# A change to a kernel

A Trainium2 kernel in raw Bass. Each change is traced through the code before it is run; then its result is given, and at the end why.

## The inputs

The reference program's inputs, by name, type and shape:

~~~text
dense_ctx: float32 [2048, 16]
ids: int32 [2048, 32]
tbl_0: float32 [1000, 128]
tbl_1: float32 [12500, 128]
tbl_2: float32 [1000, 128]
tbl_3: float32 [1000, 128]
tbl_4: float32 [1250, 128]
tbl_5: float32 [12500, 128]
tbl_6: float32 [125000, 128]
tbl_7: float32 [1000, 128]
tbl_8: float32 [1250, 128]
tbl_9: float32 [12500, 128]
tbl_10: float32 [1000, 128]
tbl_11: float32 [1000, 128]
tbl_12: float32 [1250, 128]
tbl_13: float32 [1000, 128]
tbl_14: float32 [12500, 128]
tbl_15: float32 [12500, 128]
tbl_16: float32 [1000, 128]
tbl_17: float32 [1000, 128]
tbl_18: float32 [12500, 128]
tbl_19: float32 [1000, 128]
tbl_20: float32 [1000, 128]
tbl_21: float32 [1000, 128]
tbl_22: float32 [1000, 128]
tbl_23: float32 [1000, 128]
tbl_24: float32 [1000, 128]
tbl_25: float32 [12500, 128]
tbl_26: float32 [12500, 128]
tbl_27: float32 [12500, 128]
tbl_28: float32 [1000, 128]
tbl_29: float32 [1000, 128]
tbl_30: float32 [1000, 128]
tbl_31: float32 [1000, 128]
W_top1: float32 [512, 512]
b_top1: float32 [512]
W_top2: float32 [512, 256]
b_top2: float32 [256]
W_top3: float32 [256, 1]
~~~

## The kernel

This version passes the check below.

~~~python
from contextlib import ExitStack
import concourse.bass as bass
from concourse import mybir
F32 = mybir.dt.float32
F32R = mybir.dt.float32r
I32 = mybir.dt.int32
ALU = mybir.AluOpType
ACT = mybir.ActivationFunctionType
P = 128
N_FEAT = 32
N_DENSE = 16
HALF = N_FEAT // 2
N_SEL = 12
SEL_ROWS = 1000
SEL_K = 8
SEL_P = SEL_ROWS // SEL_K
SEL_P16 = SEL_P // 16 * 16
K_HALF = SEL_K // 2
N_GATH = N_FEAT - N_SEL
CHUNK = 4
CHUNKS = [(c, min(CHUNK, N_GATH - c)) for c in range(0, N_GATH, CHUNK)]
NC = len(CHUNKS)
PAIR = 2 * P
UNITS = N_SEL // 2
UNIT_SLOTS = 3
RAW_SLOTS = 4
def feature_slots(shapes):
    small = [f for f in range(N_FEAT) if shapes[f][0] == SEL_ROWS]
    selected = small[:N_SEL]
    return selected, [f for f in range(N_FEAT) if f not in selected]
def weight_rows(slots):
    def pair(a, b):
        i, j = sorted((slots[a], slots[b]))
        return i * N_FEAT - i * (i + 1) // 2 + j - i - 1
    n_pairs = N_FEAT * (N_FEAT - 1) // 2
    rows = []
    for g in [8 * k + e + 2 * j for k in range(2) for e in range(2) for j in range(4)]:
        for f in range(N_FEAT):
            h = f - HALF
            if f < HALF:
                rows.append(pair(f, g + HALF))
            elif h < g:
                rows.append(pair(f, g + HALF))
            elif h > g:
                rows.append(pair(g, h))
            else:
                rows.append(n_pairs + g)
    return rows
def dlrm_tower(nc, dense, ids, ids_selected, tables_selected, tables_gathered,
               w1, b1, w2, b2, w3, identity, row_numbers, upper_mask, out):
    n_samples = ids.shape[0]
    n_tiles = n_samples // P
    n_pairs = n_tiles // 2
    last = n_pairs - 1
    h1_n, h2_n = w2.shape
    K1, K2, K3 = w1.shape[0] // P, h1_n // P, h2_n // P
    assert n_pairs >= 3 and (K1, K2, K3) == (4, 4, 2) and NC == 5 and UNITS == 6 and n_pairs >= 4
    with ExitStack() as ctx:
        def sb(name, shape, dt=F32):
            return ctx.enter_context(nc.sbuf_tensor(name, shape, dt))
        def psum(name, shape, dt=F32):
            return ctx.enter_context(nc.psum_tensor(name, shape, dt))
        def sem(name):
            return ctx.enter_context(nc.semaphore(name))
        rows_T = sb("rows_T", [P, 2, P, N_FEAT])
        table_hi = sb("table_hi", [P, N_SEL, SEL_K, P], F32R)
        table_lo = sb("table_lo", [P, N_SEL, SEL_K, P], F32R)
        gathered = sb("gathered", [P, 2, N_GATH, P])
        onehot = sb("onehot", [P, 2, K_HALF, 2, PAIR], F32R)
        id_rows = sb("id_rows", [P, UNIT_SLOTS, 2, PAIR], I32)
        tile_ids = sb("tile_ids", [P, n_tiles, N_GATH], I32)
        dense_sb = sb("dense_sb", [P, n_tiles, 2, N_DENSE])
        ident = sb("ident", [P, P])
        row_no = sb("row_no", [P, SEL_K])
        dense_now = sb("dense_now", [P, 2, N_DENSE])
        upper = sb("upper", [P, HALF // 2, HALF], I32)
        diagonal = sb("diagonal", [P, HALF // 2, HALF])
        pairs = sb("pairs", [P, 2, 2, HALF, N_FEAT])
        w1_sb = sb("w1_sb", [P, K1, h1_n])
        w2_sb = sb("w2_sb", [P, K2, h2_n])
        w3_sb = sb("w3_sb", [P, K3])
        b1_sb = sb("b1_sb", [P, K2])
        b2_sb = sb("b2_sb", [P, K3])
        x0 = sb("x0", [P, K1, PAIR])
        x1 = sb("x1", [P, K2, PAIR])
        x2 = sb("x2", [P, K3, PAIR])
        y_sb = sb("y_sb", [1, PAIR])
        raw_slots = [pairs[:, 0, :, :, :].rearrange("p h g f -> p (h g f)"),
                     pairs[:, 1, :, :, :].rearrange("p h g f -> p (h g f)"),
                     x0[:, :, :].rearrange("p k s -> p (k s)"),
                     x1[:, :, :].rearrange("p k s -> p (k s)")]
        def raw(f):
            return raw_slots[f % RAW_SLOTS]
        sel_ps = psum("sel_ps", [P, 2, 2, PAIR])
        gram_ps = psum("gram_ps", [P, 4 * 16 * N_FEAT])
        work_ps = psum("work_ps", [P, 2, CHUNK, P])
        chunk_bank = [0, 1, 0, 0, 1, 1, 1, 1, 1, 1]
        pairs_bank = [1, 0]
        def layer_ps(bank, n):
            return work_ps[:, bank, 2 * n:2 * n + 2, :].rearrange("p a s -> p (a s)")
        def blocks():
            return gram_ps[:, :].rearrange("p (s q g e) -> p q g e s", q=4, g=HALF, e=2)
        row_no_in = sem("row_no_in")
        ident_in = sem("ident_in")
        consts_in = sem("consts_in")
        weights_in = sem("weights_in")
        table_in = [sem(f"table_in{f}") for f in range(N_SEL)]
        id_row_in = [sem(f"id_row_in{s}") for s in range(UNIT_SLOTS)]
        first_ids_in = sem("first_ids_in")
        tile_ids_in = sem("tile_ids_in")
        chunk_in = [[sem(f"chunk_in{b}_{c}") for c in range(NC)] for b in range(2)]
        hi_ready = sem("hi_ready")
        table_ready = sem("table_ready")
        onehot_ready = sem("onehot_ready")
        onehot_used = sem("onehot_used")
        sel_moved = sem("sel_moved")
        chunk_turned = sem("chunk_turned")
        chunk_moved = sem("chunk_moved")
        gram_done = sem("gram_done")
        gram_read = sem("gram_read")
        pairs_merged = sem("pairs_merged")
        pairs_ready = sem("pairs_ready")
        x0_done = sem("x0_done")
        x0_ready = sem("x0_ready")
        x1_done = sem("x1_done")
        x1_ready = sem("x1_ready")
        x2_done = sem("x2_done")
        x2_ready = sem("x2_ready")
        y_done = sem("y_done")
        y_ready = sem("y_ready")
        out_stored = sem("out_stored")
        def at(i, o, per_pair, more=0):
            return i * per_pair + (o * per_pair + more)
        def known_first(i, o):
            return isinstance(i, int) and i + o == 0
        block = ctx.enter_context(nc.Block())
        @block.sync
        def _(sp):
            def load_id_rows(i, o, u):
                slot = u % UNIT_SLOTS
                if u >= UNIT_SLOTS:
                    sp.wait_ge(onehot_ready, at(i, o, 2 * UNITS, 2 * (u - UNIT_SLOTS + 1)))
                elif not known_first(i, o):
                    sp.wait_ge(onehot_ready, at(i, o - 1, 2 * UNITS, 2 * (u + UNITS - UNIT_SLOTS + 1)))
                rows = ids_selected[2 * u:2 * u + 2, bass.ds(at(i, o, PAIR), PAIR)]
                sp.dma_start(id_rows[:, slot, :, :], rows.unsqueeze(0).broadcast_to([P, 2, PAIR])
                             ).then_inc(id_row_in[slot], 16)
            def load_table(f):
                if f >= RAW_SLOTS:
                    sp.wait_ge(table_ready, f - RAW_SLOTS + 1)
                sp.dma_start(raw(f)[0:SEL_P16, :], tables_selected[f, 0:SEL_P16, :]).then_inc(table_in[f], 16)
                sp.dma_start(raw(f)[SEL_P16:SEL_P, :], tables_selected[f, SEL_P16:SEL_P, :]
                             ).then_inc(table_in[f], 16)
            sp.dma_start(row_no[:, :], row_numbers).then_inc(row_no_in, 16)
            load_id_rows(0, 0, 0)
            load_table(0)
            load_table(1)
            load_id_rows(0, 0, 1)
            load_table(2)
            sp.dma_start(ident[:, :], identity).then_inc(ident_in, 16)
            load_table(3)
            for u in range(2, UNITS):
                load_id_rows(0, 0, u)
                load_table(2 * u)
                load_table(2 * u + 1)
            for q in range(4):
                for e in range(2):
                    part = slice(32 * q + 16 * e, 32 * q + 16 * e + 16)
                    sp.dma_start(upper[part, :, :], upper_mask[0:16, e::2, :]).then_inc(consts_in, 16)
                    sp.dma_start(diagonal[part, :, :], identity[e:HALF:2, 0:HALF].unsqueeze(0).broadcast_to(
                        [16, HALF // 2, HALF])).then_inc(consts_in, 16)
                    sp.dma_start(dense_sb[part, :, :, :].rearrange("s t h k -> s (t h) k"),
                                 dense.rearrange("(t s q) k -> q s t k", s=16, q=4)[q]).then_inc(consts_in, 16)
            for src, dst in ((w1.rearrange("(k p) n -> p k n", p=P), w1_sb[:, :, :]),
                             (w2.rearrange("(k p) n -> p k n", p=P), w2_sb[:, :, :]),
                             (w3, w3_sb[:, :]), (b1, b1_sb[:, :]), (b2, b2_sb[:, :])):
                sp.dma_start(dst, src).then_inc(weights_in, 16)
            with sp.Fori(0, n_pairs - 1) as i:
                for u in range(UNITS):
                    load_id_rows(i, 1, u)
            sp.wait_ge(out_stored, n_pairs * 16)
        @block.gpsimd
        def _(pool):
            for p in range(n_pairs):
                for t in range(2):
                    if p == 0 and t == 0:
                        pool.wait_ge(first_ids_in, 16)
                    elif p == 0:
                        pool.wait_ge(tile_ids_in, 16)
                    for c, (first, n) in enumerate(CHUNKS):
                        if p > 0:
                            pool.wait_ge(chunk_turned, 2 * NC * (p - 1) + NC * t + c + 1)
                        pool.nop(nofuse=True)
                        for g in range(first, first + n):
                            slot_id = tile_ids[:, 2 * p + t, g:g + 1]
                            nc.gpsimd.indirect_dma_start(
                                gathered[:, t, g, :], None, tables_gathered[g],
                                bass.IndirectOffsetOnAxis(ap=slot_id, axis=0)).then_inc(chunk_in[t][c], 16)
        @block.tensor
        def _(pe):
            def turn(i, o, cc):
                t, c = divmod(cc, NC)
                first, n = CHUNKS[c]
                pe.wait_ge(chunk_in[t][c], at(i, o, 16 * n, 16 * n))
                if cc == 1 and not known_first(i, o):
                    pe.wait_ge(sel_moved, at(i, o, UNITS, 1))
                elif cc == 4 and known_first(i, o):
                    pe.wait_ge(chunk_moved, 2)
                elif cc == 4:
                    pe.wait_ge(x0_ready, at(i, o - 1, 2, 1))
                elif cc >= 2:
                    pe.wait_ge(chunk_moved, at(i, o, 2 * NC, 1 if cc == 2 else cc))
                for g in range(n):
                    last_op = nc.tensor.transpose(work_ps[:, chunk_bank[cc], g, :], gathered[:, t, first + g, :],
                                                  ident[:, :])
                last_op.then_inc(chunk_turned, 1)
            def select(i, o, u):
                for h in range(2):
                    pe.wait_ge(onehot_ready, at(i, o, 2 * UNITS, 2 * u + h + 1))
                    if h == 0 and u >= 2:
                        pe.wait_ge(sel_moved, at(i, o, UNITS, u - 1))
                    elif h == 0 and not known_first(i, o):
                        pe.wait_ge(sel_moved, at(i, o - 1, UNITS, UNITS + u - 1))
                    for e in range(2):
                        for kk in range(K_HALF):
                            k = h * K_HALF + kk
                            for part in (table_hi, table_lo):
                                last_op = nc.tensor.matmul(sel_ps[:, u % 2, e, :], part[0:SEL_P, 2 * u + e, k, :],
                                                           onehot[0:SEL_P, h, kk, e, :],
                                                           start=(e == 0 and k == 0 and part is table_hi),
                                                           stop=(e == 1 and k == SEL_K - 1 and part is table_lo))
                    last_op.then_inc(onehot_used, 1)
            def gram(i, o, t, h):
                if h == 0:
                    pe.wait_ge(chunk_moved, at(i, o, 2 * NC, NC * (t + 1)))
                if t == 0 and h == 0:
                    pe.wait_ge(sel_moved, at(i, o, UNITS, UNITS))
                if not (known_first(i, o) and t == 0 and h == 0):
                    pe.wait_ge(gram_read, at(i, o, 4, 2 * t + h))
                for s in range(P // 8):
                    first = P // 2 * h + 4 * s
                    rows = rows_T[:, t, first:first + 4, :].rearrange("p a g -> p (a g)")
                    last_op = nc.tensor.matmul(gram_ps[:, P * s:P * s + P], rows, rows, start=True, stop=True)
                last_op.then_inc(gram_done, 1)
            def turn_pairs(i, o, t, bank):
                pe.wait_ge(pairs_ready, at(i, o, 2, t + 1))
                for k in range(2):
                    for h in range(2):
                        g = HALF // 2 + 4 * k
                        last_op = nc.tensor.transpose(
                            work_ps[:, bank, 2 * k + h, :],
                            pairs[:, t, h, g:g + 4, :].rearrange("p g f -> p (g f)"), ident[:, :])
                last_op.then_inc(x0_done, 1)
            def layer3(i, o):
                pe.wait_ge(x2_ready, at(i, o, 1, 1))
                for k in range(K3):
                    last_op = nc.tensor.matmul(layer_ps(1, 0)[0:1, :], w3_sb[:, k:k + 1], x2[:, k, :],
                                               start=(k == 0), stop=(k == K3 - 1))
                last_op.then_inc(y_done, 1)
            def layer1(i, o, m):
                for n in range(2):
                    for k in range(K1):
                        first = (2 * m + n) * P
                        last_op = nc.tensor.matmul(layer_ps(0, n), w1_sb[:, k, first:first + P],
                                                   x0[:, k, :], start=(k == 0), stop=(k == K1 - 1))
                last_op.then_inc(x1_done, 1)
            def layer2(i, o):
                pe.wait_ge(x1_ready, at(i, o, 2, 2))
                for n in range(K3):
                    for k in range(K2):
                        last_op = nc.tensor.matmul(layer_ps(0, n), w2_sb[:, k, n * P:(n + 1) * P],
                                                   x1[:, k, :], start=(k == 0), stop=(k == K2 - 1))
                last_op.then_inc(x2_done, 1)
            def to_first_gram(i, o):
                turn(i, o, 0)
                turn(i, o, 1)
                select(i, o, 2)
                turn(i, o, 2)
                pe.wait_ge(chunk_moved, at(i, o, 2 * NC, 2))
                turn_pairs(i, o - 1, 0, pairs_bank[0])
                select(i, o, 3)
                turn(i, o, 3)
                select(i, o, 4)
                turn(i, o, 4)
                pe.wait_ge(chunk_moved, at(i, o, 2 * NC, 4))
                turn_pairs(i, o - 1, 1, pairs_bank[1])
                select(i, o, 5)
                turn(i, o, 5)
                pe.wait_ge(x0_ready, at(i, o - 1, 2, 2))
                layer1(i, o - 1, 0)
                turn(i, o, 6)
                gram(i, o, 0, 0)
                turn(i, o, 7)
                pe.wait_ge(x1_ready, at(i, o - 1, 2, 1))
                layer1(i, o - 1, 1)
                gram(i, o, 0, 1)
                turn(i, o, 8)
            for u in range(UNITS):
                pe.wait_ge(table_ready, 2 * u + 2)
                select(0, 0, u)
                if u == 1:
                    pe.wait_ge(ident_in, 16)
                for cc in ((), (0,), (1, 2), (3, 4), (5,), (6, 7))[u]:
                    turn(0, 0, cc)
            turn(0, 0, 8)
            gram(0, 0, 0, 0)
            select(0, 1, 0)
            gram(0, 0, 0, 1)
            turn(0, 0, 9)
            gram(0, 0, 1, 0)
            select(0, 1, 1)
            gram(0, 0, 1, 1)
            pe.wait_ge(weights_in, 80)
            with pe.Fori(0, n_pairs - 2) as i:
                to_first_gram(i, 1)
                select(i, 2, 0)
                turn(i, 1, 9)
                layer2(i, 0)
                gram(i, 1, 1, 0)
                select(i, 2, 1)
                layer3(i, 0)
                gram(i, 1, 1, 1)
            def layer1_tile(t):
                for n in range(K2):
                    for k in range(K1):
                        last_op = nc.tensor.matmul(work_ps[:, t, n, :], w1_sb[:, k, n * P:(n + 1) * P],
                                                   x0[:, k, t * P:(t + 1) * P],
                                                   start=(k == 0), stop=(k == K1 - 1))
                last_op.then_inc(x1_done, 1)
            def layer2_tile(t):
                pe.wait_ge(x1_ready, 2 * last + t + 1)
                for n in range(K3):
                    for k in range(K2):
                        last_op = nc.tensor.matmul(work_ps[:, t, n, :], w2_sb[:, k, n * P:(n + 1) * P],
                                                   x1[:, k, t * P:(t + 1) * P],
                                                   start=(k == 0), stop=(k == K2 - 1))
                last_op.then_inc(x2_done, 1)
            def layer3_tile(t):
                pe.wait_ge(x2_ready, last + t + 1)
                for k in range(K3):
                    last_op = nc.tensor.matmul(work_ps[0:1, t, K3, :], w3_sb[:, k:k + 1],
                                               x2[:, k, t * P:(t + 1) * P],
                                               start=(k == 0), stop=(k == K3 - 1))
                last_op.then_inc(y_done, 1)
            to_first_gram(0, last)
            turn(0, last, 9)
            layer2(0, last - 1)
            gram(0, last, 1, 0)
            layer3(0, last - 1)
            turn_pairs(0, last, 0, 0)
            gram(0, last, 1, 1)
            pe.wait_ge(x0_ready, 2 * last + 1)
            layer1_tile(0)
            pe.wait_ge(y_ready, last)
            turn_pairs(0, last, 1, 1)
            pe.wait_ge(x0_ready, 2 * last + 2)
            layer1_tile(1)
            layer2_tile(0)
            layer2_tile(1)
            layer3_tile(0)
            layer3_tile(1)
        @block.scalar
        def _(act):
            def move_chunk(i, o, cc):
                t, c = divmod(cc, NC)
                first, n = CHUNKS[c]
                act.wait_ge(chunk_turned, at(i, o, 2 * NC, cc + 1))
                nc.scalar.activation(
                    rows_T[:, t, :, N_SEL + first:N_SEL + first + n],
                    work_ps[:, chunk_bank[cc], 0:n, :].rearrange("p f s -> p s f"), ACT.Copy).then_inc(chunk_moved, 1)
            def move_unit(i, o, u):
                if u == 0 and not known_first(i, o):
                    act.wait_ge(gram_done, at(i, o, 4))
                act.wait_ge(onehot_used, at(i, o, 2 * UNITS, 2 * u + 2))
                nc.scalar.activation(rows_T[:, :, :, 2 * u:2 * u + 2].rearrange("p t s e -> p (t s) e"),
                                     sel_ps[:, u % 2, :, :].rearrange("p e s -> p s e"), ACT.Copy
                                     ).then_inc(sel_moved, 1)
            def move_x0(i, o, t, bank):
                act.wait_ge(x0_done, at(i, o, 2, t + 1))
                for e in range(2):
                    last_op = nc.scalar.activation(
                        x0[:, e::2, t * P:(t + 1) * P].rearrange("p k (r s) -> p k r s", s=16),
                        work_ps[:, bank, :, :].rearrange("p (k h) (q e s) -> p k h q e s", k=2, q=4, e=2)[
                            :, :, :, :, e, :].rearrange("p k h q s -> p k (h q) s"), ACT.Copy)
                last_op.then_inc(x0_ready, 1)
            def move_x1(i, o, m):
                act.wait_ge(x1_done, at(i, o, 2, m + 1))
                for n in range(2 * m, 2 * m + 2):
                    last_op = nc.scalar.activation(x1[:, n, :], layer_ps(0, n % 2), ACT.Relu,
                                                   bias=b1_sb[:, n:n + 1])
                last_op.then_inc(x1_ready, 1)
            def move_x2(i, o):
                act.wait_ge(x2_done, at(i, o, 1, 1))
                for n in range(K3):
                    last_op = nc.scalar.activation(x2[:, n, :], layer_ps(0, n), ACT.Relu,
                                                   bias=b2_sb[:, n:n + 1])
                last_op.then_inc(x2_ready, 1)
            def move_y(i, o):
                act.wait_ge(y_done, at(i, o, 1, 1))
                if not known_first(i, o):
                    act.wait_ge(out_stored, at(i, o, 16))
                nc.scalar.activation(y_sb[:, :].rearrange("p (r s q) -> p r q s", q=4, s=16),
                                     layer_ps(1, 0)[0:1, :].rearrange("p (r q s) -> p r q s", q=4, s=16),
                                     ACT.Copy).then_inc(y_ready, 1)
                act.wait_ge(y_ready, at(i, o, 1, 1))
                act.dma_start(out[:, bass.ds(at(i, o, PAIR), PAIR)], y_sb[:, :]).then_inc(out_stored, 16)
            def step(i, o):
                move_chunk(i, o, 0)
                move_chunk(i, o, 1)
                move_unit(i, o, 2)
                move_chunk(i, o, 2)
                move_x0(i, o - 1, 0, pairs_bank[0])
                move_unit(i, o, 3)
                move_chunk(i, o, 3)
                move_unit(i, o, 4)
                move_chunk(i, o, 4)
                move_x0(i, o - 1, 1, pairs_bank[1])
                move_unit(i, o, 5)
                move_chunk(i, o, 5)
                move_x1(i, o - 1, 0)
                move_chunk(i, o, 6)
                move_chunk(i, o, 7)
                move_x1(i, o - 1, 1)
                move_chunk(i, o, 8)
                move_chunk(i, o, 9)
                move_x2(i, o - 1)
            def step_and_next(i, o):
                step(i, o)
                move_y(i, o - 1)
                move_unit(i, o + 1, 0)
                move_unit(i, o + 1, 1)
            act.dma_start(tile_ids[:, 0, :], ids[0:P, :]).then_inc(first_ids_in, 16)
            act.dma_start(tile_ids[:, 1:, :], ids[P:, :].rearrange("(t p) g -> p t g", p=P)
                          ).then_inc(tile_ids_in, 16)
            def split_table(f):
                act.wait_ge(table_in[f], 32)
                nc.scalar.activation(table_hi[0:SEL_P, f, :, :].rearrange("p k d -> p (k d)"),
                                     raw(f)[0:SEL_P, :], ACT.Copy).then_inc(hi_ready, 1)
            split_table(0)
            split_table(1)
            for u in range(UNITS):
                if u + 1 < UNITS:
                    split_table(2 * u + 2)
                    split_table(2 * u + 3)
                move_unit(0, 0, u)
                for cc in ((), (0,), (1, 2), (3, 4), (5,), (6, 7))[u]:
                    move_chunk(0, 0, cc)
            move_chunk(0, 0, 8)
            move_chunk(0, 0, 9)
            move_unit(0, 1, 0)
            move_unit(0, 1, 1)
            act.wait_ge(weights_in, 80)
            step_and_next(0, 1)
            with act.Fori(0, n_pairs - 3) as i:
                step_and_next(i, 2)
            step(0, last)
            def move_x1_tile(t):
                act.wait_ge(x1_done, 2 * last + t + 1)
                for n in range(K2):
                    last_op = nc.scalar.activation(x1[:, n, t * P:(t + 1) * P], work_ps[:, t, n, :],
                                                   ACT.Relu, bias=b1_sb[:, n:n + 1])
                last_op.then_inc(x1_ready, 1)
            def move_x2_tile(t):
                act.wait_ge(x2_done, last + t + 1)
                for n in range(K3):
                    last_op = nc.scalar.activation(x2[:, n, t * P:(t + 1) * P], work_ps[:, t, n, :],
                                                   ACT.Relu, bias=b2_sb[:, n:n + 1])
                last_op.then_inc(x2_ready, 1)
            def move_y_tile(t):
                act.wait_ge(y_done, last + t + 1)
                if t == 0:
                    act.wait_ge(out_stored, 16 * last)
                nc.scalar.activation(
                    y_sb[:, t * P:(t + 1) * P].rearrange("p (r s q) -> p r q s", q=4, s=16),
                    work_ps[0:1, t, K3, :].rearrange("p (r q s) -> p r q s", q=4, s=16), ACT.Copy
                ).then_inc(y_ready, 1)
            move_y(0, last - 1)
            move_x0(0, last, 0, 0)
            move_x0(0, last, 1, 1)
            move_x1_tile(0)
            move_x1_tile(1)
            move_x2_tile(0)
            move_x2_tile(1)
            move_y_tile(0)
            move_y_tile(1)
            act.wait_ge(y_ready, last + 2)
            act.dma_start(out[:, last * PAIR:n_samples], y_sb[:, :]).then_inc(out_stored, 16)
        @block.vector
        def _(dve):
            def compare(i, o, u):
                slot = u % UNIT_SLOTS
                dve.wait_ge(id_row_in[slot], at(i, o, 16 * UNITS // UNIT_SLOTS, 16 * (u // UNIT_SLOTS + 1)))
                for h in range(2):
                    if not (known_first(i, o) and u == 0):
                        dve.wait_ge(onehot_used, at(i, o, 2 * UNITS, 2 * u + h - 1))
                    for kk in range(K_HALF):
                        k = h * K_HALF + kk
                        last_op = nc.vector.tensor_scalar(onehot[:, h, kk, :, :].rearrange("p e s -> p (e s)"),
                                                          id_rows[:, slot, :, :].rearrange("p e s -> p (e s)"),
                                                          row_no[:, k:k + 1], None, ALU.is_equal)
                    last_op.then_inc(onehot_ready, 1)
            def turn_gram(i, o, t, h):
                dve.wait_ge(gram_done, at(i, o, 4, 2 * t + h + 1))
                for q in range(4):
                    quadrant = slice(32 * q, 32 * q + 32)
                    last_op = nc.vector.transpose(pairs[quadrant, t, h, :, :], blocks()[quadrant, q, :, :, :])
                last_op.then_inc(gram_read, 1)
            def merge_pairs(i, o, t):
                dve.wait_ge(gram_read, at(i, o, 4, 2 * t + 2))
                dve.nop(nofuse=True)
                nc.vector.tensor_copy(dense_now[:, :, :].rearrange("p h k -> p (h k)"),
                                      dense_sb[:, bass.ds(at(i, o, 2, t), 1), :, :].rearrange("p t h k -> p (t h k)"))
                lower_half = pairs[:, t, :, HALF // 2:, HALF:]
                nc.vector.copy_predicated(lower_half, upper[:, :, :].unsqueeze(1).broadcast_to([P, 2, HALF // 2, HALF]),
                                          pairs[:, t, :, 0:HALF // 2, 0:HALF]).then_inc(pairs_merged, 1)
                dve.wait_ge(pairs_merged, at(i, o, 2, t + 1))
                dve.nop(nofuse=True)
                nc.vector.copy_predicated(
                    lower_half,
                    diagonal[:, :, :].bitcast(I32).unsqueeze(1).broadcast_to([P, 2, HALF // 2, HALF]),
                    dense_now[:, :, :].unsqueeze(2).broadcast_to([P, 2, HALF // 2, HALF])).then_inc(pairs_ready, 1)
            def split_table(f):
                dve.wait_ge(hi_ready, f + 1)
                nc.vector.tensor_tensor(table_lo[0:SEL_P, f, :, :].rearrange("p k d -> p (k d)"),
                                        raw(f)[0:SEL_P, :],
                                        table_hi[0:SEL_P, f, :, :].rearrange("p k d -> p (k d)").bitcast(F32),
                                        ALU.subtract).then_inc(table_ready, 1)
            def to_first_gram(i, o):
                turn_gram(i, o - 1, 1, 1)
                compare(i, o, 3)
                merge_pairs(i, o - 1, 1)
                compare(i, o, 4)
                compare(i, o, 5)
            def grams_and_next(i, o):
                compare(i, o + 1, 0)
                turn_gram(i, o, 0, 0)
                turn_gram(i, o, 0, 1)
                merge_pairs(i, o, 0)
                compare(i, o + 1, 1)
                turn_gram(i, o, 1, 0)
                compare(i, o + 1, 2)
            dve.wait_ge(row_no_in, 16)
            compare(0, 0, 0)
            split_table(0)
            split_table(1)
            for u in range(1, UNITS):
                split_table(2 * u)
                split_table(2 * u + 1)
                compare(0, 0, u)
            dve.wait_ge(consts_in, 384)
            grams_and_next(0, 0)
            with dve.Fori(0, n_pairs - 2) as i:
                to_first_gram(i, 1)
                grams_and_next(i, 1)
            to_first_gram(0, last)
            turn_gram(0, last, 0, 0)
            turn_gram(0, last, 0, 1)
            merge_pairs(0, last, 0)
            turn_gram(0, last, 1, 0)
            turn_gram(0, last, 1, 1)
            merge_pairs(0, last, 1)
def kernel(**inputs):
    import numpy as np
    import concourse.bacc as bacc
    from concourse.bass_utils import run_bass_kernel_spmd
    tables = [np.asarray(inputs[f"tbl_{f}"]) for f in range(N_FEAT)]
    selected, gathered = feature_slots([t.shape for t in tables])
    ids = np.asarray(inputs["ids"])
    arrays = {
        "dense": np.asarray(inputs["dense_ctx"]),
        "ids": ids[:, gathered],
        "ids_selected": ids[:, selected].T,
        "tables_selected": np.stack([tables[f].reshape(SEL_P, SEL_K * P) for f in selected]),
        **{f"table_{f}": tables[f] for f in gathered},
        "w1": np.asarray(inputs["W_top1"])[weight_rows(selected + gathered)],
        "b1": np.asarray(inputs["b_top1"]).reshape(-1, P).T,
        "w2": np.asarray(inputs["W_top2"]),
        "b2": np.asarray(inputs["b_top2"]).reshape(-1, P).T,
        "w3": np.asarray(inputs["W_top3"]).reshape(-1, P).T,
        "identity": np.eye(P, dtype=np.float32),
        "row_numbers": np.arange(P * SEL_K, dtype=np.float32).reshape(P, SEL_K),
        "upper_mask": np.tile(np.triu(np.ones((HALF, HALF), np.int32), 1), (P, 1, 1)),
    }
    arrays = {name: np.ascontiguousarray(a) for name, a in arrays.items()}
    nc = bacc.Bacc("TRN2", target_bir_lowering=False, num_devices=1)
    dram = {name: nc.dram_tensor(name, a.shape, mybir.dt.from_np(a.dtype), kind="ExternalInput").ap()
            for name, a in arrays.items()}
    n_samples = ids.shape[0]
    out = nc.dram_tensor("out", (1, n_samples), F32, kind="ExternalOutput").ap()
    dlrm_tower(nc, dram["dense"], dram["ids"], dram["ids_selected"], dram["tables_selected"],
               [dram[f"table_{f}"] for f in gathered], dram["w1"], dram["b1"], dram["w2"], dram["b2"],
               dram["w3"], dram["identity"], dram["row_numbers"], dram["upper_mask"], out)
    result = run_bass_kernel_spmd(nc, [arrays], core_ids=[0])
    return result.results[0]["out"].reshape(n_samples, 1)
~~~

## The check

Each version is built for the chip and then run in the instruction-level simulator with its race detector on. The run must end, and the outputs must be finite and agree with the reference within bounds. A version can fail by a data race, a semaphore race, a deadlock, NaN or inf, wrong values, a read of memory that it has not written, or a refusal by the build. The simulator fills memory that was never written with NaN and refuses most reads of bytes that still belong to an earlier tile.

## Change 1, to the kernel above

~~~diff
--- before.py
+++ after.py
@@ -196,6 +196,10 @@
                             nc.gpsimd.indirect_dma_start(
                                 gathered[:, t, g, :], None, tables_gathered[g],
                                 bass.IndirectOffsetOnAxis(ap=slot_id, axis=0)).then_inc(chunk_in[t][c], 16)
+                            if g == first and NC * (2 * p + t) + c > 2 * NC:
+                                bt, bc = divmod((NC * t + c - 1) % (2 * NC), NC)
+                                pool.wait_ge(chunk_in[bt][bc], 16 * CHUNKS[bc][1] * (p + 1 if t or c else p))
+                                pool.nop(nofuse=True)
         @block.tensor
         def _(pe):
             def turn(i, o, cc):
~~~

### Trace

1. There is one hunk, in the `block.gpsimd` loop. After the first gather of a chunk (`g == first`), and only when `NC * (2 * p + t) + c > 2 * NC`, it computes `bt, bc`, waits on `chunk_in[bt][bc]` and adds `pool.nop(nofuse=True)`. It touches semaphores `chunk_in[2][5]` only. No buffer, PSUM bank, access pattern or increment changes.

2. Constants. N_GATH = 32 − 12 = 20 and CHUNK = 4, so CHUNKS holds firsts 0, 4, 8, 12, 16, each with n = 4, and NC = 5. Each gather does `.then_inc(chunk_in[t][c], 16)`, so a chunk adds 64 per pair. Once pair p's chunk is issued and landed, `chunk_in[t][c]` holds 64·(p+1). PE waits for the same figure: `at(i, o, 16 * n, 16 * n)`.

3. Which trips wait? Let G = 5·(2p+t)+c. Pair 0 has G from 0 to 9, so none wait. At p=1, t=0, c=0, G = 10, which is not above 10, so it does not wait. The first waiting trip is p=1, t=0, c=1, with G = 11. Python loops unroll everything here, so the condition is decided at build time.

4. Does each wait name the chunk issued just before, with a reachable value?
 - p=1, t=0, c=1: (0+1−1)%10 = 0, giving (0,0) and value 64·2 = 128. Pair 0 gave 64 and pair 1's chunk 0, already issued in full, gives 64. Sum 128.
 - p=1, t=1, c=0: (5−1)%10 = 4, giving (0,4). `t or c` is true, so 128. That chunk was issued just before; sum 128.
 - p=2, t=0, c=0: (−1)%10 = 9, giving (1,4). The else arm gives 64·2 = 128, which is pairs 0 and 1 of that chunk; reached without pair 2.
 - Last trip, p = n_pairs−1, t=1, c=4: (5+4−1) = 8, giving (1,3), value 64·n_pairs. All its gathers were issued earlier.
 The conditional sits inside parentheses, so the else arm is 64·p and not a bare p.

5. Can the wait block for ever? Its increments come from gathers that precede it on the same Pool queue, and a DMA engine does not itself wait on semaphores. So completion of chunk G−1 needs nothing that Pool issues later. PE's `turn` for chunk G may stall until the other three gathers go out, but those depend only on chunk G−1's data landing. The other Pool wait, `chunk_turned >= 2 * NC * (p - 1) + NC * t + c + 1`, comes before the chunk and refers to the previous pair's turn of the same slot. For p=1, c=1 it asks for 2, which pair 0's `turn` calls supply. PE's progress there needs pair-0 chunks, all issued earlier. No cycle closes.

6. Could other increments meet the wait early? The Trainium skill's DMA page warns that DMAs sharing one semaphore fill an intermediate count. Here four gathers share `chunk_in[bt][bc]`, but the awaited value is the sum of everything issued on it so far, so every one must be complete. The next increments on that semaphore are in Pool's own program after this wait: at p=2, c=0 on (0,0), for the p=1, c=1 wait. No later increment can stand in, and none is unordered with the wait. Nothing clears these semaphores.

7. PE also waits on these semaphores; is that ordering altered? The increments keep their places, and the reuse guard `chunk_turned` stays before every chunk with p > 0. PE has passed its pair p−1 wait before pair p's increments are issued, as that guard shows.

8. Does delaying three gathers expose `gathered[:, t, g, :]`? The slot's previous reader was turned before the first gather, and waiting later only widens that gap. `tile_ids` is written once and awaited in pair 0 through `first_ids_in` and `tile_ids_in`; nothing rewrites it.

9. Neighbours and legality. The new wait stands between gather `first` and gather `first+1`, followed by a nop exactly shaped like the `pool.wait_ge(chunk_turned, ...)` / `pool.nop(nofuse=True)` sequence. A wait on the sequencer holds the gathers behind it, and the nop reads no memory. `bt` and `bc` are fresh names assigned just before use; `CHUNKS[bc][1]` indexes 0 to 4.

10. Weighing: the change limits Pool to roughly one outstanding chunk plus one gather. The riskiest new access is the wrap wait at t=0, c=0 from p=2, closed by `else p`, which asks for only what earlier pairs issued. No fault is found; the forecast is a pass with some lost overlap.

Verdict before the run: it passes the check (chance of passing: 95 in 100).

### Result

The version passed the check. It also gave the right result on a Trainium2 chip.

## Why change 1 passed

A near version failed with a semaphore race:

~~~text
SemaphoreRace: Pool (I-355) waits for semaphore $123 chunk_in0_2 >= 80, which can be met by Pool (I-350) (incremented it to 80) and also by Pool (I-353) (incremented it to 96): on hardware the wait may pass after either.
~~~

From that version to this one:

~~~diff
--- before.py
+++ after.py
@@ -23,5 +23,4 @@
 PAIR = 2 * P
 UNITS = N_SEL // 2
-BURST = 5
 UNIT_SLOTS = 3
 RAW_SLOTS = 4
@@ -183,5 +182,4 @@
         @block.gpsimd
         def _(pool):
-            issued = 0
             for p in range(n_pairs):
                 for t in range(2):
@@ -199,7 +197,7 @@
                                 gathered[:, t, g, :], None, tables_gathered[g],
                                 bass.IndirectOffsetOnAxis(ap=slot_id, axis=0)).then_inc(chunk_in[t][c], 16)
-                            issued += 1
-                            if p > 0 and issued % BURST == 0 and g > first:
-                                pool.wait_ge(chunk_in[t][c], 16 * n * p + 16 * (g - first))
+                            if g == first and NC * (2 * p + t) + c > 2 * NC:
+                                bt, bc = divmod((NC * t + c - 1) % (2 * NC), NC)
+                                pool.wait_ge(chunk_in[bt][bc], 16 * CHUNKS[bc][1] * (p + 1 if t or c else p))
                                 pool.nop(nofuse=True)
         @block.tensor
~~~

The riskiest place is several gathers in flight on one `chunk_in[t][c]`. The near version waited inside a chunk: its `issued` count reaches 50 at pair 1, t=0, g=9 (40 gathers of pair 0, then 10), so with `BURST` 5 it asked `chunk_in[0][2]` for 64 + 16·1 = 80. By then the gathers of g=8 and g=9 were both issued. The message gives both increments: to 80 and to 96, either able to meet the wait.

The rule is in the message and in the skill's DMA page: each of 16 engines posts its own +1, so two DMAs sharing a semaphore can fill a partial count with neither known to have landed.

The passing line waits on the chunk before: `pool.wait_ge(chunk_in[bt][bc], 16 * CHUNKS[bc][1] * (p + 1 if t or c else p))`. All four of that chunk's gathers are issued, and the one gather issued since is on another semaphore. The value is everything issued: pair 1, c=1 asks (0,0) for 64·2 = 128; pair 2, c=0 asks (1,4) for 64·2 = 128. The next increment of that semaphore comes later in Pool's program, behind this wait. The wait also cannot block for ever, since its gathers precede it on Pool.

The trace in hindsight. The forecast was right. Step 6 decided it: the awaited value is the sum of everything issued on that semaphore, and the next increments stand after the wait. Step 4 supplied the values for it, and they recount correctly, 128, 128, 128 and 64·n_pairs, with the wrap at t=0, c=0 taking `p`. The simulator's pass settles the doubts of steps 5 and 6 there, deadlock and a wait met by other increments; on the chip, the result shows a right answer. No step rested on left-out lines.

To carry over. When a throttling wait is added behind DMAs that share a semaphore, compare the awaited value with the sum of all increments issued on it by that point: anything less can be met by different DMAs, unless the increments left out are ordered after those the wait counts.
